# A change to a kernel

A Trainium2 kernel in raw Bass. Each change is traced through the code before it is run; then its result is given, and at the end why.

## The inputs

From the reference program:

~~~python
kernel_name = 'mk_lm_tower_d1_tok_ids768_r4_317f6e'
~~~

The reference program's inputs, by name, type and shape:

~~~text
x: int32 [16, 128]
mask_BS_i1_0: int32 [16, 128]
L0_tok_tok_table: float32 [30522, 192]
L0_tok_seg_table: float32 [2, 192]
L0_tok_pos_table: float32 [128, 192]
L0_tok_gamma: float32 [192]
L0_tok_beta: float32 [192]
L0_attn_qA: float32 [192, 48]
L0_attn_qB: float32 [48, 192]
L0_attn_kA: float32 [192, 48]
L0_attn_kB: float32 [48, 192]
L0_attn_vA: float32 [192, 48]
L0_attn_vB: float32 [48, 192]
L0_attn_o_w: float32 [192, 192]
L0_ffn_w_fc: float32 [768, 192]
L0_ffn_b_fc: float32 [768]
L0_ffn_w_proj: float32 [192, 768]
L0_ffn_b_proj: float32 [192]
L0_ffn_alpha_e: float32 [3]
L0_ffn_alpha_r: float32 [3]
~~~

## The kernel

This version passes the check below. Lines that stand in the diff are not repeated here, as marked.

~~~python
import concourse.bass as bass
from concourse import mybir
from contextlib import ExitStack
B, T, D = 16, 128, 192
HEADS, HD = 6, 32
RANK = 48
HID = 768
KH = D // 2
HPB = HEADS // 2
PB = 512
VW = HD + 1
GROUP = 4
NG = B // GROUP
GT = GROUP * T
HC = HID // 128
EPS = 1e-5
MASKED = -1e30
SCALE = float(HD) ** -0.5
# ... lines 19 to 26 stand in the diff
    fp32, bf16 = mybir.dt.float32, mybir.dt.bfloat16
    ALU, ACT, AX = mybir.AluOpType, mybir.ActivationFunctionType, mybir.AxisListType
    ctx = ExitStack()
    with ctx:
        def sb(name, shape, dt=fp32):
            return ctx.enter_context(nc.sbuf_tensor(name, shape, dt))
        def sem(name):
            return ctx.enter_context(nc.semaphore(name))
        ids_sb = sb("ids_sb", [T, B], mybir.dt.int32)
        seg_i = sb("seg_i", [T, B], mybir.dt.int32)
        seg_f = sb("seg_f", [T, B])
        seg_rows = sb("seg_rows", [T, 2 * D])
        seg_diff = sb("seg_diff", [T, D])
        pos_sb = sb("pos_sb", [T, D])
        gamma_sb = sb("gamma_sb", [T, D])
        beta_sb = sb("beta_sb", [T, D])
        projA = sb("projA", [RANK, 3 * D])
        projB = sb("projB", [RANK, 3 * D])
        wqkv = sb("wqkv", [KH, 2 * 3 * D])
        wo_sb = sb("wo_sb", [KH, 2 * D])
        fc_raw = sb("fc_raw", [KH, 2 * HID])
        w0 = sb("w0", [KH, 2 * HID])
        proj_raw = sb("proj_raw", [128, HC * D])
        w1 = sb("w1", [128, HC * D])
        bfc_sb = sb("bfc_sb", [128, HC])
        b0 = sb("b0", [128, HC])
        bproj_sb = sb("bproj_sb", [T, D])
        b1 = sb("b1", [T, D])
        alphas = sb("alphas", [NC9, 2])
        m_in_sb = sb("m_in_sb", [NC9, D])
        m_out_sb = sb("m_out_sb", [NC9, HID])
        mix = sb("mix", [NC9, D + 1])
        ones9 = sb("ones9", [NC9, T])
        cos_sb = sb("cos_sb", [T, HD])
        sin_sb = sb("sin_sb", [T, HD])
        ident = sb("ident", [128, 128])
        ident_b = sb("ident_b", [128, 128], bf16)
        causal = sb("causal", [128, T], bf16)
        half_neg = sb("half_neg", [T, 1])
        eps_sb = sb("eps_sb", [T, 1])
        H = sb("H", [T, B * D])
        seg_add = sb("seg_add", [T, D])
        emb_sum = sb("emb_sum", [T, D])
        bn = [sb(f"bn{k}", [T, 6]) for k in range(3)]
        mv = [sb(f"mv{k}", [T, 2]) for k in range(3)]
        ve = [sb(f"ve{k}", [T, 1]) for k in range(3)]
        rstd = [sb(f"rstd{k}", [T, 1]) for k in range(3)]
        x1 = sb("x1", [T, D])
        x1T = sb("x1T", [KH, 2 * T])
        cos_part = sb("cos_part", [T, 2 * D])
        sin_part = sb("sin_part", [T, 2 * D])
        qk = sb("qk", [T, 2 * D])
        qkT = sb("qkT", [KH, 4 * T])
        vaug = sb("vaug", [T, B * HEADS * VW])
        smax = sb("smax", [T, HEADS])
        nmax = sb("nmax", [T, HEADS])
        p = sb("p", [T, HEADS * T])
        pT = sb("pT", [T, HEADS * T])
        rsum = sb("rsum", [T, HEADS])
        o = sb("o", [T, D])
        oT = sb("oT", [KH, 2 * T])
        x2 = sb("x2", [T, D])
        x2T = sb("x2T", [KH, 2 * B * T])
        hT = sb("hT", [128, HC * GT])
        def pb(name, banks=1):
            return ctx.enter_context(nc.psum_tensor(name, [128, banks * PB], fp32))
        ps_qk, ps_v, ps_pv, ps_ow, ps_x = (pb(f"ps_{n}")[:, :] for n in ("qk", "v", "pv", "ow", "x"))
        ps_s = pb("ps_s", HPB)
        s_bank = [ps_s[:, j * PB:(j + 1) * PB] for j in range(HPB)]
        s_all = ps_s[:, :].rearrange("p (j n) -> p j n", j=HPB)[:, :, 0:2 * T]
        ps_w = [ps_qk, ps_v, *s_bank, ps_pv]
        ps_c = [ps_ow, ps_x]
        ps_h = [ps_x, *s_bank[:2]]
        ps_y = [ps_qk, ps_v, ps_pv, ps_ow]
        ids_in = sem("ids_in")
        emb_in = sem("emb_in")
        attn_in = sem("attn_in")
        rope_in = sem("rope_in")
        ffn_in = sem("ffn_in")
        tok_in = [sem(f"tok_in{b}") for b in range(B)]
        tok_rows = sem("tok_rows")
        pool_c = sem("pool_c")
        consts_done = sem("consts_done")
        seg_done = sem("seg_done")
        wqkv_ps = sem("wqkv_ps")
        wqkv_done = sem("wqkv_done")
        mix_done = sem("mix_done")
        coef_ps = sem("coef_ps")
        coef_used = sem("coef_used")
        emb_done = sem("emb_done")
        stats = [sem(f"stats{k}") for k in range(3)]
        rstd_done = [sem(f"rstd_done{k}") for k in range(3)]
        ve_done = [sem(f"ve_done{k}") for k in range(3)]
        bn_done = [sem(f"bn_done{k}") for k in range(3)]
        seg_added = sem("seg_added")
        emb_summed = sem("emb_summed")
        scaled = sem("scaled")
        h1_done = sem("h1_done")
        rope_parts = sem("rope_parts")
        smax_done = sem("smax_done")
        rsum_done = sem("rsum_done")
        norm0_done = sem("norm0_done")
        h0_done = sem("h0_done")
        x1_done = sem("x1_done")
        x1T_ps = sem("x1T_ps")
        x1T_done = sem("x1T_done")
        qk_ps = sem("qk_ps")
        v_ps = sem("v_ps")
        v_done = sem("v_done")
        qk_done = sem("qk_done")
        qkT_ps = sem("qkT_ps")
        qkT_done = sem("qkT_done")
        s_ps = sem("s_ps")
        max_done = sem("max_done")
        p_done = sem("p_done")
        pT_ps = sem("pT_ps")
        pT_done = sem("pT_done")
        pv_ps = sem("pv_ps")
        o_done = sem("o_done")
        oT_ps = sem("oT_ps")
        oT_done = sem("oT_done")
        ow_ps = sem("ow_ps")
        x2_done = sem("x2_done")
        x2T_ps = sem("x2T_ps")
        x2T_done = sem("x2T_done")
        res_done = sem("res_done")
        h_ps = sem("h_ps")
        h_done = sem("h_done")
        h_used = sem("h_used")
        y_done = sem("y_done")
        stored = sem("stored")
# ... lines 158 to 166 stand in the diff
                step(t)
        def wait_apart(eng, sem, count):
            if not isinstance(count, int):
                eng.wait_ge(sem, 1)
            eng.wait_ge(sem, count)
        def is_row(t, d):
            return not isinstance(t, int) or 0 <= t - d < B
        def later(t, d=0):
            return not isinstance(t, int) or t - d >= 1
        @block.sync
        def _(sp):
            sp.dma_start(ids_sb[:, :], ids).then_inc(ids_in, 16)
            sp.dma_start(seg_i[:, :], seg).then_inc(emb_in, 16)
            sp.dma_start(seg_rows[:, :], seg_table.partition_broadcast(T)).then_inc(emb_in, 16)
            sp.dma_start(pos_sb[:, :], pos_table).then_inc(emb_in, 16)
            sp.dma_start(gamma_sb[:, :], gamma.partition_broadcast(T)).then_inc(emb_in, 16)
            sp.dma_start(beta_sb[:, :], beta.partition_broadcast(T)).then_inc(emb_in, 16)
            sp.dma_start(cos_sb[:, :], rope_cos).then_inc(rope_in, 16)
            sp.dma_start(sin_sb[:, :], rope_sin).then_inc(rope_in, 16)
            for b in range(B):
                sp.wait_ge(tok_in[b], 16)
                sp.sem_inc(tok_rows, 1)
            with sp.Fori(0, NG) as g:
                sp.wait_ge(y_done, g * GROUP + GROUP)
                sp.dma_start(out[bass.ts(g, GROUP), :, :].rearrange("b t d -> t b d"),
                             H[:, bass.ts(g, GROUP * D)].rearrange("t (b d) -> t b d", d=D))\
                  .then_inc(stored, 16)
            sp.wait_ge(stored, 16 * NG)
# ... lines 195 to 204 stand in the diff
            pool.memset(vaug[:, :], 1.0).then_inc(pool_c, 1)
            pool.memset(half_neg[:, :], -0.5).then_inc(pool_c, 1)
            pool.memset(eps_sb[:, :], EPS).then_inc(pool_c, 1)
            pool.memset(ones9[:, :], 1.0).then_inc(pool_c, 1)
            pool.wait_ge(pool_c, 7)
            for m in (ident, ident_b):
                pool.affine_select(out=m[:, :], in_=m[:, :], compare_op=ALU.not_equal, fill=1.0, base=0,
                                   pattern=[[-1, 128]], channel_multiplier=1).then_inc(consts_done, 1)
            pool.affine_select(out=causal[:, :], in_=causal[:, :], compare_op=ALU.is_ge, fill=MASKED, base=0,
                               pattern=[[-1, T]], channel_multiplier=1).then_inc(consts_done, 1)
            pool.wait_ge(seg_done, 3)
            def inv_std(k, b):
                wait_apart(pool, stats[k], b + 1)
                pool.tensor_tensor(ve[k][:, :], mv[k][:, 1:2], eps_sb[:, :], ALU.add).then_inc(ve_done[k], 1)
                pool.wait_ge(ve_done[k], b + 1)
# ... lines 220 to 225 stand in the diff
                                       seg_f[:, bass.ds(b, 1)].to_broadcast([T, D]), ALU.mult)\
                        .then_inc(seg_added, 1)
                    wait_apart(pool, seg_added, b + 1)
                    pool.tensor_tensor(emb_sum[:, :], seg_add[:, :], pos_sb[:, :], ALU.add)\
                        .then_inc(emb_summed, 1)
# ... lines 231 to 250 stand in the diff
            act.dma_start(projB[:, :], qkvB).then_inc(attn_in, 16)
            act.dma_start(wo_sb[:, :].rearrange("p (c n) -> p c n", c=2),
                          o_w.rearrange("(c p) n -> p c n", p=KH)).then_inc(attn_in, 16)
            act.dma_start(alphas[:, 0:1], alpha_e).then_inc(ffn_in, 16)
            act.dma_start(alphas[:, 1:2], alpha_r).then_inc(ffn_in, 16)
            act.dma_start(m_in_sb[:, :], m_in).then_inc(ffn_in, 16)
            act.dma_start(m_out_sb[:, :], m_out).then_inc(ffn_in, 16)
            act.dma_start(fc_raw[:, :].rearrange("p (c n) -> p c n", c=2),
                          w_fc.rearrange("(c p) n -> p c n", p=KH)).then_inc(ffn_in, 16)
            act.dma_start(proj_raw[:, :].rearrange("p (c n) -> p c n", c=HC),
                          w_proj.rearrange("(c p) n -> p c n", p=128)).then_inc(ffn_in, 16)
            act.dma_start(bfc_sb[:, :], b_fc).then_inc(ffn_in, 16)
            act.dma_start(bproj_sb[:, :], b_proj.partition_broadcast(T)).then_inc(ffn_in, 16)
            for n in range(6):
                act.wait_ge(wqkv_ps, n + 1)
                c, j = n % 2, n // 2
                act.copy(wqkv[:, c * 3 * D + j * D:c * 3 * D + (j + 1) * D], ps_w[n][0:KH, 0:D])\
                   .then_inc(wqkv_done, 1)
# ... lines 269 to 303 stand in the diff
                if is_row(t, LAG_S):
                    b = t - LAG_S
                    act.wait_ge(max_done, b + 1)
                    if later(t, LAG_S):
                        act.wait_ge(pT_ps, b)
                    for h in range(HEADS):
                        e = act.activation(p[:, h * T:(h + 1) * T],
# ... lines 311 to 316 stand in the diff
                if later(g, 0):
                    act.wait_ge(h_used, (g - 1) * HC + m + 1)
                act.activation(hT[:, m * GT:(m + 1) * GT], ps_h[m % 3][:, :], ACT.Gelu_apprx_tanh,
                               bias=b0[:, m:m + 1]).then_inc(h_done, 1)
            for m in range(HC):
                gelu(0, m)
            with act.Fori(1, NG) as g:
                for m in range(HC):
                    gelu(g, m)
        @block.vector
        def _(dve):
            dve.wait_ge(emb_in, 5 * 16)
            dve.tensor_copy(seg_f[:, :], seg_i[:, :]).then_inc(seg_done, 1)
# ... lines 330 to 354 stand in the diff
                wait_apart(dve, bn_done[k], b + 1)
                dve.bn_aggr(mv[k][:, :], bn[k][:, :]).then_inc(stats[k], 1)
            def normalize(k, b, dst, x, done):
                dve.wait_ge(rstd_done[k], b + 1)
# ... lines 359 to 380 stand in the diff
                    sp3 = sin_part[:, :].rearrange("p (h e) -> p h e", e=HD)
                    half = HD // 2
                    dve.wait_ge(qk_ps, b + 1)
                    if later(t, 0):
                        dve.wait_ge(qk_done, b)
                    dve.tensor_tensor(cos_part[:, :].rearrange("p (h e) -> p h e", e=HD), q3,
                                      cos_sb[:, :].unsqueeze(1).to_broadcast([T, 2 * HEADS, HD]), ALU.mult)\
                       .then_inc(rope_parts, 1)
                    dve.tensor_tensor(sp3[:, :, 0:half], q3[:, :, half:HD],
                                      sin_sb[:, 0:half].unsqueeze(1).to_broadcast([T, 2 * HEADS, half]),
                                      ALU.mult).then_inc(rope_parts, 1)
                    dve.tensor_tensor(sp3[:, :, half:HD], q3[:, :, 0:half],
                                      sin_sb[:, half:HD].unsqueeze(1).to_broadcast([T, 2 * HEADS, half]),
                                      ALU.mult).then_inc(rope_parts, 1)
                    dve.wait_ge(rope_parts, 3 * b + 3)
                    if later(t, 0):
                        dve.wait_ge(qkT_ps, b)
                    dve.tensor_tensor(qk[:, :], cos_part[:, :], sin_part[:, :], ALU.add).then_inc(qk_done, 1)
                if is_row(t, LAG_S):
                    b = t - LAG_S
                    dve.wait_ge(s_ps, b + 1)
                    dve.tensor_reduce(smax[:, :].rearrange("p (j c) -> p j c", c=2),
                                      s_all.rearrange("p j (c k) -> p j c k", k=T), AX.X, ALU.max)\
                       .then_inc(smax_done, 1)
                    dve.wait_ge(smax_done, b + 1)
                    if later(t, LAG_S):
                        dve.wait_ge(p_done, b)
                    dve.tensor_scalar(nmax[:, :], smax[:, :], -SCALE, None, ALU.mult).then_inc(max_done, 1)
                if is_row(t, LAG_PV):
                    b = t - LAG_PV
                    pv3 = ps_pv[:, 0:HEADS * VW].rearrange("p (h e) -> p h e", e=VW)
                    dve.wait_ge(pv_ps, b + 1)
                    dve.reciprocal(rsum[:, :].unsqueeze(2), pv3[:, :, HD:VW]).then_inc(rsum_done, 1)
                    dve.wait_ge(rsum_done, b + 1)
                    if later(t, LAG_PV):
                        dve.wait_ge(oT_ps, b)
# ... lines 417 to 444 stand in the diff
        def _(pe):
            pe.wait_ge(attn_in, 3 * 16)
            for n in range(6):
# ... lines 448 to 528 stand in the diff
                    if later(t, LAG_S):
                        pe.wait_ge(pT_done, b)
                    for c in range(2):
                        for j in range(HPB):
                            pe.matmul(s_bank[j][:, c * T:(c + 1) * T], ident_b[:, :], causal[:, :],
                                      start=True, stop=False)
                        for j in range(HPB):
                            part = slice(j * HD, (j + 1) * HD)
                            mm = pe.matmul(s_bank[j][:, c * T:(c + 1) * T], qkT[part, c * T:(c + 1) * T],
# ... lines 538 to 543 stand in the diff
                    pe.wait_ge(v_done, b + 1)
                    if later(t, LAG_PV):
                        pe.wait_ge(oT_done, b)
                    for h in range(HEADS):
                        s = 2 * (h % HPB) + h // HPB
                        mm = pe.matmul(ps_pv[:, h * VW:(h + 1) * VW], pT[:, s * T:(s + 1) * T],
# ... lines 550 to 556 stand in the diff
                    pe.wait_ge(h_done, n - 2)
                for c in range(2):
                    mm = pe.matmul(ps_h[m % 3][:, :], w0[:, c * HID + m * 128:c * HID + (m + 1) * 128],
                                   x2T[:, bass.ds(g * GT + c * (B * T), GT)], start=(c == 0), stop=(c == 1))
                mm.then_inc(h_ps, 1)
            def result(g, m):
                pe.wait_ge(h_done, g * HC + m + 1)
                if m == 0 and later(g, 0):
                    pe.wait_ge(y_done, g * GROUP)
                for r in range(GROUP):
                    mm = pe.matmul(ps_y[r][:, 0:D], hT[:, m * GT + r * T:m * GT + (r + 1) * T],
                                   w1[:, m * D:(m + 1) * D], start=(m == 0), stop=(m == HC - 1))
                mm.then_inc(h_used, 1)
            for m in range(HC):
                hidden(0, m, m)
            def overlapped(g):
                for m in range(HC):
                    hidden(g + 1, m, (g + 1) * HC + m)
                    result(g, m)
            overlapped(0)
            with pe.Fori(1, NG - 1) as g:
                overlapped(g)
            for m in range(HC):
                result(NG - 1, m)
def kernel(**inputs):
    import numpy as np
    import concourse.bacc as bacc
    from concourse.bass_utils import run_bass_kernel_spmd
    a = {k: np.asarray(v) for k, v in inputs.items()}
    t = lambda k: a[k].T
    f = np.float32
    inv = f(1.0) / np.power(f(10000.0), np.arange(0, HD, 2, dtype=f) / f(HD))
    angle = np.outer(np.arange(T, dtype=f), inv).astype(f)
    cos, sin = np.cos(angle).astype(f), np.sin(angle).astype(f)
    arrays = {
        "ids": t("x"),
        "seg": t("mask_BS_i1_0"),
        "tok_table": a["L0_tok_tok_table"],
        "seg_table": a["L0_tok_seg_table"].reshape(-1),
        "pos_table": a["L0_tok_pos_table"][:T],
        "gamma": a["L0_tok_gamma"],
        "beta": a["L0_tok_beta"],
        "qkvA": np.concatenate([t("L0_attn_qA"), t("L0_attn_kA"), t("L0_attn_vA")], axis=1),
        "qkvB": np.concatenate([a["L0_attn_qB"], a["L0_attn_kB"], a["L0_attn_vB"]], axis=1),
        "o_w": a["L0_attn_o_w"],
        "w_fc": t("L0_ffn_w_fc"),
        "b_fc": a["L0_ffn_b_fc"].reshape(HC, 128).T,
        "w_proj": t("L0_ffn_w_proj"),
        "b_proj": a["L0_ffn_b_proj"],
        "alpha_e": np.repeat(a["L0_ffn_alpha_e"], len(RATIOS))[:, None],
        "alpha_r": np.tile(a["L0_ffn_alpha_r"], len(EMBEDS))[:, None],
        "m_in": np.array([[d < e for d in range(D)] for e in EMBEDS for _ in RATIOS], dtype=f),
        "m_out": np.array([[h < r * e for h in range(HID)] for e in EMBEDS for r in RATIOS], dtype=f),
        "rope_cos": np.concatenate([cos, cos], axis=1),
        "rope_sin": np.concatenate([-sin, sin], axis=1),
    }
    arrays = {k: np.ascontiguousarray(v) for k, v in arrays.items()}
    nc = bacc.Bacc("TRN2", target_bir_lowering=False, num_devices=1)
    args = [nc.dram_tensor(f"in_{k}", v.shape, mybir.dt.from_np(v.dtype), kind="ExternalInput").ap()
            for k, v in arrays.items()]
    out = nc.dram_tensor("out_0", (B, T, D), mybir.dt.float32, kind="ExternalOutput").ap()
    lm_layer(nc, *args, out)
    r = run_bass_kernel_spmd(nc, [{f"in_{k}": v for k, v in arrays.items()}], core_ids=[0])
    return r.results[0]["out_0"]
~~~

## The check

Each version is built for the chip and then run in the instruction-level simulator with its race detector on. The run must end, and the outputs must be finite and agree with the reference within bounds. A version can fail by a data race, a semaphore race, a deadlock, NaN or inf, wrong values, a read of memory that it has not written, or a refusal by the build. The simulator fills memory that was never written with NaN and refuses most reads of bytes that still belong to an earlier tile.

## Change 1, to the kernel above

~~~diff
--- before.py
+++ after.py
@@ -19,8 +19,10 @@
 EMBEDS, RATIOS = (96, 144, 192), (2, 3, 4)
 NC9 = len(EMBEDS) * len(RATIOS)
 LAG_S, LAG_PV, LAG_OW, LAG_X2 = 1, 2, 3, 4
-LEAD_EMB, LEAD_LN0, LEAD_LN1 = 3, 2, 1
+LEAD_EMB, LEAD_ST0, LEAD_LN0, LEAD_LN1 = 4, 3, 2, 1
 FIRST, LAST = -LEAD_EMB, B - 1 + LAG_X2
+COEF_STEPS = {0: range(0, 3), 1: range(3, 7), 2: range(7, 4 + HC + 1)}
+AHEAD = 3
 STEADY = (LAG_X2 + 1, B - LEAD_EMB)
 def lm_layer(nc, ids, seg, tok_table, seg_table, pos_table, gamma, beta, qkvA, qkvB, o_w,
              w_fc, b_fc, w_proj, b_proj, alpha_e, alpha_r, m_in, m_out, rope_cos, rope_sin, out):
@@ -158,9 +160,11 @@
         block = ctx.enter_context(nc.Block())
         def row(t, b):
             return t[:, bass.ts(b, D)]
-        def pipeline(eng, step):
+        def pipeline(eng, step, after=None):
             for t in range(FIRST, STEADY[0]):
                 step(t)
+                if after:
+                    after(t)
             with eng.Fori(STEADY[0], STEADY[1]) as t:
                 step(t)
             for t in range(STEADY[1], LAST + 1):
@@ -195,10 +199,12 @@
         @block.gpsimd
         def _(pool):
             pool.wait_ge(ids_in, 16)
-            for b in range(B):
+            def gather(b):
                 pool.indirect_dma_start(out=row(H, b), out_offset=None, in_=tok_table,
                                         in_offset=bass.IndirectOffsetOnAxis(ap=ids_sb[:, b:b + 1], axis=0))\
                     .then_inc(tok_in[b], 16)
+            for b in range(AHEAD):
+                gather(b)
             pool.memset(ident[:, :], 0.0).then_inc(pool_c, 1)
             pool.memset(ident_b[:, :], 0.0).then_inc(pool_c, 1)
             pool.memset(causal[:, :], 0.0).then_inc(pool_c, 1)
@@ -220,6 +226,14 @@
                 pool.tensor_tensor(rstd[k][:, :], ve[k][:, :], half_neg[:, :], ALU.pow)\
                     .then_inc(rstd_done[k], 1)
             def step(t):
+                if is_row(t, -LEAD_LN0):
+                    b = t + LEAD_LN0
+                    wait_apart(pool, norm0_done, b + 1)
+                    pool.tensor_tensor(row(H, b), row(H, b), gamma_sb[:, :], ALU.mult).then_inc(scaled, 1)
+                    wait_apart(pool, scaled, b + 1)
+                    pool.tensor_tensor(row(H, b), row(H, b), beta_sb[:, :], ALU.add).then_inc(h0_done, 1)
+                if is_row(t, -LEAD_ST0):
+                    inv_std(0, t + LEAD_ST0)
                 if is_row(t, -LEAD_EMB):
                     b = t + LEAD_EMB
                     pool.tensor_tensor(seg_add[:, :], seg_diff[:, :],
@@ -231,20 +245,19 @@
                     wait_apart(pool, emb_summed, b + 1)
                     pool.wait_ge(tok_rows, b + 1)
                     pool.tensor_tensor(row(H, b), row(H, b), emb_sum[:, :], ALU.add).then_inc(emb_done, 1)
-                    inv_std(0, b)
+                if is_row(t, LAG_OW):
+                    inv_std(2, t - LAG_OW)
                 if is_row(t, -LEAD_LN0):
-                    b = t + LEAD_LN0
-                    wait_apart(pool, norm0_done, b + 1)
-                    pool.tensor_tensor(row(H, b), row(H, b), gamma_sb[:, :], ALU.mult).then_inc(scaled, 1)
-                    wait_apart(pool, scaled, b + 1)
-                    pool.tensor_tensor(row(H, b), row(H, b), beta_sb[:, :], ALU.add).then_inc(h0_done, 1)
-                    inv_std(1, b)
-                if is_row(t, LAG_OW):
-                    b = t - LAG_OW
-                    inv_std(2, b)
-                    wait_apart(pool, x2_done, b + 1)
-                    pool.tensor_tensor(row(H, b), row(H, b), b1[:, :], ALU.add).then_inc(res_done, 1)
-            pipeline(pool, step)
+                    inv_std(1, t + LEAD_LN0)
+            def more_rows(t):
+                for b in range(AHEAD + (t - FIRST) * 2, min(AHEAD + (t - FIRST) * 2 + 2, B)):
+                    gather(b)
+            pipeline(pool, step, more_rows)
+            with pool.Fori(0, NG) as g:
+                wait_apart(pool, x2_done, g * GROUP + GROUP)
+                rows = H[:, bass.ts(g, GROUP * D)].rearrange("t (b d) -> t b d", d=D)
+                pool.tensor_tensor(rows, rows, b1[:, :].unsqueeze(1).to_broadcast([T, GROUP, D]), ALU.add)\
+                    .then_inc(res_done, 1)
         @block.scalar
         def _(act):
             act.dma_start(projA[:, :], qkvA).then_inc(attn_in, 16)
@@ -269,35 +282,6 @@
             def step(t):
                 if is_row(t, 0):
                     b = t
-                    act.wait_ge(x1T_ps, b + 1)
-                    if later(t, 0):
-                        act.wait_ge(v_ps, b)
-                    act.copy(x1T[:, :], ps_v[0:KH, 0:2 * T]).then_inc(x1T_done, 1)
-                if is_row(t, LAG_S):
-                    b = t - LAG_S
-                    act.wait_ge(qkT_ps, b + 1)
-                    if later(t, LAG_S):
-                        act.wait_ge(s_ps, b)
-                    act.copy(qkT[:, :], ps_qk[0:KH, 0:4 * T]).then_inc(qkT_done, 1)
-                if is_row(t, LAG_OW):
-                    b = t - LAG_OW
-                    act.wait_ge(oT_ps, b + 1)
-                    if later(t, LAG_OW):
-                        act.wait_ge(ow_ps, b)
-                    act.copy(oT[:, :], ps_pv[0:KH, 0:2 * T]).then_inc(oT_done, 1)
-                if is_row(t, LAG_X2):
-                    b = t - LAG_X2
-                    act.wait_ge(x2T_ps, b + 1)
-                    act.copy(x2T[:, :].rearrange("p (c n) -> p c n", c=2)[:, :, bass.ts(b, T)],
-                             ps_ow[0:KH, 0:2 * T].rearrange("p (c n) -> p c n", c=2)).then_inc(x2T_done, 1)
-                if is_row(t, LAG_PV):
-                    b = t - LAG_PV
-                    act.wait_ge(pT_ps, b + 1)
-                    if later(t, LAG_PV):
-                        act.wait_ge(pv_ps, b)
-                    act.copy(pT[:, :].rearrange("p (j n) -> p j n", j=HPB), s_all).then_inc(pT_done, 1)
-                if is_row(t, 0):
-                    b = t
                     act.wait_ge(v_ps, b + 1)
                     act.copy(vaug[:, bass.ts(b, HEADS * VW)].rearrange("p (h e) -> p h e", e=VW)[:, :, 0:HD],
                              ps_v[:, 0:D].rearrange("p (h e) -> p h e", e=HD)).then_inc(v_done, 1)
@@ -311,6 +295,35 @@
                                            s_bank[h // 2][:, (h % 2) * T:(h % 2 + 1) * T],
                                            ACT.Exp, bias=nmax[:, h:h + 1], scale=SCALE)
                     e.then_inc(p_done, 1)
+                if is_row(t, -LEAD_LN1):
+                    b = t + LEAD_LN1
+                    act.wait_ge(x1T_ps, b + 1)
+                    if later(t, -LEAD_LN1):
+                        act.wait_ge(qk_ps, b)
+                    act.copy(x1T[:, :], ps_v[0:KH, 0:2 * T]).then_inc(x1T_done, 1)
+                if is_row(t, 0):
+                    b = t
+                    act.wait_ge(qkT_ps, b + 1)
+                    if later(t):
+                        act.wait_ge(s_ps, b)
+                    act.copy(qkT[:, :], ps_qk[0:KH, 0:4 * T]).then_inc(qkT_done, 1)
+                if is_row(t, LAG_S):
+                    b = t - LAG_S
+                    act.wait_ge(pT_ps, b + 1)
+                    if later(t, LAG_S):
+                        act.wait_ge(pv_ps, b)
+                    act.copy(pT[:, :].rearrange("p (j n) -> p j n", j=HPB), s_all).then_inc(pT_done, 1)
+                if is_row(t, LAG_PV):
+                    b = t - LAG_PV
+                    act.wait_ge(oT_ps, b + 1)
+                    if later(t, LAG_PV):
+                        act.wait_ge(ow_ps, b)
+                    act.copy(oT[:, :], ps_pv[0:KH, 0:2 * T]).then_inc(oT_done, 1)
+                if is_row(t, LAG_X2):
+                    b = t - LAG_X2
+                    act.wait_ge(x2T_ps, b + 1)
+                    act.copy(x2T[:, :].rearrange("p (c n) -> p c n", c=2)[:, :, bass.ts(b, T)],
+                             ps_ow[0:KH, 0:2 * T].rearrange("p (c n) -> p c n", c=2)).then_inc(x2T_done, 1)
             pipeline(act, step)
             def gelu(g, m):
                 act.wait_ge(h_ps, g * HC + m + 1)
@@ -330,25 +343,6 @@
             dve.tensor_tensor(pos_sb[:, :], pos_sb[:, :], seg_rows[:, 0:D], ALU.add).then_inc(seg_done, 1)
             dve.tensor_tensor(seg_diff[:, :], seg_rows[:, D:2 * D], seg_rows[:, 0:D], ALU.subtract)\
                .then_inc(seg_done, 1)
-            dve.wait_ge(ffn_in, 8 * 16)
-            dve.tensor_scalar(mix[:, 0:D], m_in_sb[:, :], alphas[:, 0:1], alphas[:, 1:2], ALU.mult, ALU.mult)\
-               .then_inc(mix_done, 1)
-            dve.tensor_tensor(mix[:, D:D + 1], alphas[:, 0:1], alphas[:, 1:2], ALU.mult).then_inc(mix_done, 1)
-            for n in range(4):
-                dve.wait_ge(coef_ps, n + 1)
-                k, w = n, HID // 2
-                dve.tensor_tensor(w0[:, k * w:(k + 1) * w], fc_raw[:, k * w:(k + 1) * w],
-                                  ps_c[n % 2][0:KH, 0:w], ALU.mult).then_inc(coef_used, 1)
-            for m in range(HC):
-                n = 4 + m
-                dve.wait_ge(coef_ps, n + 1)
-                dve.tensor_tensor(w1[:, m * D:(m + 1) * D], proj_raw[:, m * D:(m + 1) * D],
-                                  ps_c[n % 2][:, 0:D], ALU.mult)
-                dve.tensor_tensor(b0[:, m:m + 1], bfc_sb[:, m:m + 1], ps_c[n % 2][:, D:D + 1], ALU.mult)\
-                   .then_inc(coef_used, 1)
-            n = 4 + HC
-            dve.wait_ge(coef_ps, n + 1)
-            dve.tensor_tensor(b1[:, :], bproj_sb[:, :], ps_c[n % 2][:, 0:D], ALU.mult).then_inc(coef_used, 1)
             dve.wait_ge(rope_in, 2 * 16)
             def layer_stats(k, b, x):
                 dve.bn_stats(bn[k][:, :], x).then_inc(bn_done[k], 1)
@@ -359,22 +353,25 @@
                 dve.tensor_scalar(dst, x, mv[k][:, 0:1], rstd[k][:, 0:1], ALU.subtract, ALU.mult)\
                    .then_inc(done, 1)
             def step(t):
+                if is_row(t, -LEAD_LN0):
+                    b = t + LEAD_LN0
+                    normalize(0, b, row(H, b), row(H, b), norm0_done)
+                if is_row(t, LAG_X2):
+                    b = t - LAG_X2
+                    if later(t, LAG_X2):
+                        dve.wait_ge(x2T_ps, b)
+                    normalize(2, b, x2[:, :], row(H, b), x2_done)
                 if is_row(t, -LEAD_LN1):
                     b = t + LEAD_LN1
                     if later(t, -LEAD_LN1):
                         dve.wait_ge(x1T_ps, b)
                     normalize(1, b, x1[:, :], row(H, b), x1_done)
-                if is_row(t, -LEAD_LN0):
-                    b = t + LEAD_LN0
-                    normalize(0, b, row(H, b), row(H, b), norm0_done)
-                if is_row(t, LAG_OW):
-                    b = t - LAG_OW
-                    dve.wait_ge(ow_ps, b + 1)
-                    dve.tensor_tensor(row(H, b), row(H, b), ps_ow[:, 0:D], ALU.add).then_inc(h1_done, 1)
-                    wait_apart(dve, h1_done, b + 1)
-                    if later(t, LAG_OW):
-                        dve.wait_ge(x2_done, b)
-                    layer_stats(2, b, row(H, b))
+                if is_row(t, -LEAD_ST0):
+                    b = t + LEAD_ST0
+                    wait_apart(dve, emb_done, b + 1)
+                    if later(t, -LEAD_ST0):
+                        dve.wait_ge(norm0_done, b)
+                    layer_stats(0, b, row(H, b))
                 if is_row(t, 0):
                     b = t
                     q3 = ps_qk[:, 0:2 * D].rearrange("p (h e) -> p h e", e=HD)
@@ -417,28 +414,48 @@
                     dve.tensor_tensor(o[:, :].rearrange("p (h e) -> p h e", e=HD), pv3[:, :, 0:HD],
                                       rsum[:, :].unsqueeze(2).to_broadcast([T, HEADS, HD]), ALU.mult)\
                        .then_inc(o_done, 1)
-                if is_row(t, -LEAD_EMB):
-                    b = t + LEAD_EMB
-                    wait_apart(dve, emb_done, b + 1)
-                    if later(t, -LEAD_EMB):
-                        dve.wait_ge(norm0_done, b)
-                    layer_stats(0, b, row(H, b))
+                if is_row(t, LAG_OW):
+                    b = t - LAG_OW
+                    dve.wait_ge(ow_ps, b + 1)
+                    dve.tensor_tensor(row(H, b), row(H, b), ps_ow[:, 0:D], ALU.add).then_inc(h1_done, 1)
+                    wait_apart(dve, h1_done, b + 1)
+                    if later(t, LAG_OW):
+                        dve.wait_ge(x2_done, b)
+                    layer_stats(2, b, row(H, b))
                 if is_row(t, -LEAD_LN0):
                     b = t + LEAD_LN0
                     wait_apart(dve, h0_done, b + 1)
                     if later(t, -LEAD_LN0):
                         dve.wait_ge(x1_done, b)
                     layer_stats(1, b, row(H, b))
-                if is_row(t, LAG_OW):
-                    b = t - LAG_OW
-                    if later(t, LAG_OW):
-                        dve.wait_ge(x2T_ps, b)
-                    normalize(2, b, x2[:, :], row(H, b), x2_done)
-            pipeline(dve, step)
+            def mix_weights(t):
+                if t == FIRST:
+                    dve.wait_ge(ffn_in, 8 * 16)
+                    dve.tensor_scalar(mix[:, 0:D], m_in_sb[:, :], alphas[:, 0:1], alphas[:, 1:2],
+                                      ALU.mult, ALU.mult).then_inc(mix_done, 1)
+                    dve.tensor_tensor(mix[:, D:D + 1], alphas[:, 0:1], alphas[:, 1:2], ALU.mult)\
+                       .then_inc(mix_done, 1)
+                for n in COEF_STEPS.get(t, ()):
+                    dve.wait_ge(coef_ps, n + 1)
+                    src = ps_c[n % 2]
+                    if n < 4:
+                        w = slice(n * HID // 2, (n + 1) * HID // 2)
+                        dve.tensor_tensor(w0[:, w], fc_raw[:, w], src[0:KH, 0:HID // 2], ALU.mult)\
+                           .then_inc(coef_used, 1)
+                    elif n < 4 + HC:
+                        m = n - 4
+                        w = slice(m * D, (m + 1) * D)
+                        dve.tensor_tensor(w1[:, w], proj_raw[:, w], src[:, 0:D], ALU.mult)
+                        dve.tensor_tensor(b0[:, m:m + 1], bfc_sb[:, m:m + 1], src[:, D:D + 1], ALU.mult)\
+                           .then_inc(coef_used, 1)
+                    else:
+                        dve.tensor_tensor(b1[:, :], bproj_sb[:, :], src[:, 0:D], ALU.mult)\
+                           .then_inc(coef_used, 1)
+            pipeline(dve, step, mix_weights)
             with dve.Fori(0, NG) as g:
                 dve.wait_ge(h_used, g * HC + HC)
+                dve.wait_ge(res_done, g + 1)
                 for r in range(GROUP):
-                    dve.wait_ge(res_done, g * GROUP + r + 1)
                     x = H[:, bass.ds(g * (GROUP * D) + r * D, D)]
                     dve.tensor_tensor(x, x, ps_y[r][:, 0:D], ALU.add).then_inc(y_done, 1)
         @block.tensor
@@ -448,81 +465,22 @@
                 c, j = n % 2, n // 2
                 pe.matmul(ps_w[n][0:KH, 0:D], projA[:, j * D + c * KH:j * D + (c + 1) * KH],
                           projB[:, j * D:(j + 1) * D], start=True, stop=True).then_inc(wqkv_ps, 1)
-            pe.wait_ge(mix_done, 2)
             pe.wait_ge(consts_done, 3)
-            w = HID // 2
-            for n in range(4 + HC + 1):
-                if n >= 2:
-                    pe.wait_ge(coef_used, n - 1)
-                dst = ps_c[n % 2]
-                if n < 4:
-                    c, k = n // 2, n % 2
-                    mm = pe.matmul(dst[0:KH, 0:w], mix[:, c * KH:(c + 1) * KH], m_out_sb[:, k * w:(k + 1) * w],
-                                   start=True, stop=True)
-                elif n < 4 + HC:
-                    m = n - 4
-                    mm = pe.matmul(dst[:, 0:D + 1], m_out_sb[:, m * 128:(m + 1) * 128], mix[:, :],
-                                   start=True, stop=True)
-                else:
-                    mm = pe.matmul(dst[:, 0:D], ones9[:, :], mix[:, 0:D], start=True, stop=True)
-                mm.then_inc(coef_ps, 1)
             pe.wait_ge(wqkv_done, 6)
             def step(t):
                 if is_row(t, 0):
                     b = t
-                    pe.wait_ge(x1_done, b + 1)
-                    if later(t, 0):
-                        pe.wait_ge(v_done, b)
+                    pe.wait_ge(x1T_done, b + 1)
                     for c in range(2):
-                        mm = pe.transpose(ps_v[0:KH, c * T:(c + 1) * T], x1[:, c * KH:(c + 1) * KH], ident[:, :])
-                    mm.then_inc(x1T_ps, 1)
-                if is_row(t, LAG_S):
-                    b = t - LAG_S
-                    pe.wait_ge(qk_done, b + 1)
-                    for c in range(4):
-                        mm = pe.transpose(ps_qk[0:KH, c * T:(c + 1) * T], qk[:, c * KH:(c + 1) * KH], ident[:, :])
-                    mm.then_inc(qkT_ps, 1)
-                if is_row(t, LAG_OW):
-                    b = t - LAG_OW
-                    pe.wait_ge(o_done, b + 1)
-                    for c in range(2):
-                        mm = pe.transpose(ps_pv[0:KH, c * T:(c + 1) * T], o[:, c * KH:(c + 1) * KH], ident[:, :])
-                    mm.then_inc(oT_ps, 1)
-                if is_row(t, LAG_X2):
-                    b = t - LAG_X2
-                    pe.wait_ge(x2_done, b + 1)
-                    for c in range(2):
-                        mm = pe.transpose(ps_ow[0:KH, c * T:(c + 1) * T], x2[:, c * KH:(c + 1) * KH], ident[:, :])
-                    mm.then_inc(x2T_ps, 1)
-                if is_row(t, LAG_PV):
-                    b = t - LAG_PV
-                    pe.wait_ge(p_done, b + 1)
-                    for h in range(HEADS):
-                        mm = pe.transpose(s_bank[h // 2][:, (h % 2) * T:(h % 2 + 1) * T],
-                                          p[:, h * T:(h + 1) * T], ident[:, :])
-                    mm.then_inc(pT_ps, 1)
-                if is_row(t, LAG_OW):
-                    b = t - LAG_OW
-                    pe.wait_ge(oT_done, b + 1)
-                    if later(t, LAG_OW):
-                        pe.wait_ge(x2T_done, b)
-                    for c in range(2):
-                        mm = pe.matmul(ps_ow[:, 0:D], oT[:, c * T:(c + 1) * T], wo_sb[:, c * D:(c + 1) * D],
-                                       start=(c == 0), stop=(c == 1))
-                    mm.then_inc(ow_ps, 1)
-                if is_row(t, 0):
-                    b = t
-                    pe.wait_ge(x1T_done, b + 1)
+                        mm = pe.matmul(ps_v[:, 0:D], x1T[:, c * T:(c + 1) * T],
+                                       wqkv[:, c * 3 * D + 2 * D:(c + 1) * 3 * D], start=(c == 0), stop=(c == 1))
+                    mm.then_inc(v_ps, 1)
                     if later(t, 0):
                         pe.wait_ge(qkT_done, b)
                     for c in range(2):
                         mm = pe.matmul(ps_qk[:, 0:2 * D], x1T[:, c * T:(c + 1) * T],
                                        wqkv[:, c * 3 * D:c * 3 * D + 2 * D], start=(c == 0), stop=(c == 1))
                     mm.then_inc(qk_ps, 1)
-                    for c in range(2):
-                        mm = pe.matmul(ps_v[:, 0:D], x1T[:, c * T:(c + 1) * T],
-                                       wqkv[:, c * 3 * D + 2 * D:(c + 1) * 3 * D], start=(c == 0), stop=(c == 1))
-                    mm.then_inc(v_ps, 1)
                 if is_row(t, LAG_S):
                     b = t - LAG_S
                     pe.wait_ge(qkT_done, b + 1)
@@ -538,6 +496,15 @@
                                            qkT[part, (2 + c) * T:(3 + c) * T], start=False,
                                            stop=True)
                     mm.then_inc(s_ps, 1)
+                if is_row(t, LAG_OW):
+                    b = t - LAG_OW
+                    pe.wait_ge(oT_done, b + 1)
+                    if later(t, LAG_X2):
+                        pe.wait_ge(x2T_done, b - 1)
+                    for c in range(2):
+                        mm = pe.matmul(ps_ow[:, 0:D], oT[:, c * T:(c + 1) * T], wo_sb[:, c * D:(c + 1) * D],
+                                       start=(c == 0), stop=(c == 1))
+                    mm.then_inc(ow_ps, 1)
                 if is_row(t, LAG_PV):
                     b = t - LAG_PV
                     pe.wait_ge(pT_done, b + 1)
@@ -550,7 +517,63 @@
                                        vaug[:, bass.ds(b * (HEADS * VW) + h * VW, VW)], start=True, stop=True,
                                        skip_group_check=True)
                     mm.then_inc(pv_ps, 1)
-            pipeline(pe, step)
+                if is_row(t, 0):
+                    b = t
+                    pe.wait_ge(qk_done, b + 1)
+                    for c in range(4):
+                        mm = pe.transpose(ps_qk[0:KH, c * T:(c + 1) * T], qk[:, c * KH:(c + 1) * KH], ident[:, :])
+                    mm.then_inc(qkT_ps, 1)
+                if is_row(t, -LEAD_LN1):
+                    b = t + LEAD_LN1
+                    pe.wait_ge(x1_done, b + 1)
+                    if later(t, -LEAD_LN1):
+                        pe.wait_ge(v_done, b)
+                    for c in range(2):
+                        mm = pe.transpose(ps_v[0:KH, c * T:(c + 1) * T], x1[:, c * KH:(c + 1) * KH], ident[:, :])
+                    mm.then_inc(x1T_ps, 1)
+                if is_row(t, LAG_PV):
+                    b = t - LAG_PV
+                    pe.wait_ge(o_done, b + 1)
+                    for c in range(2):
+                        mm = pe.transpose(ps_pv[0:KH, c * T:(c + 1) * T], o[:, c * KH:(c + 1) * KH], ident[:, :])
+                    mm.then_inc(oT_ps, 1)
+                if is_row(t, LAG_X2):
+                    b = t - LAG_X2
+                    pe.wait_ge(x2_done, b + 1)
+                    if not isinstance(b, int) or b + 1 < B:
+                        pe.wait_ge(h1_done, b + 2)
+                    else:
+                        pe.wait_ge(x2T_done, b)
+                    for c in range(2):
+                        mm = pe.transpose(ps_ow[0:KH, c * T:(c + 1) * T], x2[:, c * KH:(c + 1) * KH], ident[:, :])
+                    mm.then_inc(x2T_ps, 1)
+                if is_row(t, LAG_S):
+                    b = t - LAG_S
+                    pe.wait_ge(p_done, b + 1)
+                    for h in range(HEADS):
+                        mm = pe.transpose(s_bank[h // 2][:, (h % 2) * T:(h % 2 + 1) * T],
+                                          p[:, h * T:(h + 1) * T], ident[:, :])
+                    mm.then_inc(pT_ps, 1)
+            def coefficients(t):
+                for n in COEF_STEPS.get(t, ()):
+                    pe.wait_ge(mix_done, 2)
+                    if n >= 2:
+                        pe.wait_ge(coef_used, n - 1)
+                    dst = ps_c[n % 2]
+                    if n < 4:
+                        c, k, w = n // 2, n % 2, HID // 2
+                        mm = pe.matmul(dst[0:KH, 0:w], mix[:, c * KH:(c + 1) * KH],
+                                       m_out_sb[:, k * w:(k + 1) * w], start=True, stop=True)
+                    elif n < 4 + HC:
+                        m = n - 4
+                        mm = pe.matmul(dst[:, 0:D + 1], m_out_sb[:, m * 128:(m + 1) * 128], mix[:, :],
+                                       start=True, stop=True)
+                    else:
+                        mm = pe.matmul(dst[:, 0:D], ones9[:, :], mix[:, 0:D], start=True, stop=True)
+                    mm.then_inc(coef_ps, 1)
+                if t == LAG_OW - 1:
+                    pe.wait_ge(coef_used, 4 + HC + 1)
+            pipeline(pe, step, coefficients)
             pe.wait_ge(x2T_done, B)
             def hidden(g, m, n):
                 if not isinstance(n, int) or n >= 3:
~~~

### Trace

1. Hunks in order. Constants: `LEAD_EMB` 4, new `LEAD_ST0` 3, `COEF_STEPS`, `AHEAD`, so FIRST = -4, STEADY = (5, 12), LAST = 19. `pipeline` gains `after`, called in the prologue only. Pool: gathers split, step reordered, `inv_std(0)` one step after the embedding add, and the b1 add moved to a Fori over groups (`res_done` now 4 increments). ACT: copies reordered; x1T moves to row t+1, qkT to t, pT to t-1, oT to t-2. DVE: step reordered, coefficient work moved to `mix_weights`, final loop waits `res_done` g+1. PE: matmuls first, transposes last, each transpose one step earlier; the ps_ow waits are rewritten; coefficients moved into `coefficients(t)`.

2. Do the gathers cover all rows? Rows 0-2 go first, then `more_rows(t)` at t=-4 issues 3 and 4, and t=2 issues 15. Pool step t adds row t+4 after `tok_rows` t+5: row 0 at -4, row 6 at 2, each gathered earlier. SP waits each `tok_in[b]` before `sem_inc`. The H rows are therefore landed before the add.

3. Do the coefficients deadlock? HC = 6, so n runs 0-2, 3-6, 7-10 at t = 0, 1, 2. DVE does mix at t=-4 and increments `mix_done` twice. At t=0 PE finishes its step needing, of DVE, only step-0 work (`x1_done` 2, `qk_done` 1), then issues n=0, 1, and n=2 after `coef_used` 1, which DVE gives in `mix_weights(0)`. Of PE, DVE step 1 needs only step 1 and earlier. At t = 2 = LAG_OW-1 PE executes `pe.wait_ge(coef_used, 4 + HC + 1)`, 11 increments, so ps_ow and ps_x are drained before row 0's ow matmul at t=3.

4. Cross-engine progress at a middle trip, t=8. Pool starts with `norm0_done` row 10; DVE's first act is normalize(0, 10), needing rstd0 of row 10, done in Pool step 7 (t+3). normalize(2, 4) needs rstd2 row 4, Pool step 7 (t-3). normalize(1, 9) needs rstd1 row 9, Pool step 7 (t+2). PE opens with `x1T_done` 9, from ACT step 7. Scores of row 7 need qkT row 7, ACT step 7. ow of row 5 needs oT row 5, ACT step 7. pv of row 6 needs pT row 6, ACT step 7. ACT's x1T row 9 needs PE's transpose after `v_done` 9, which is ACT's first copy of this step. No cycle appears.

5. Single-buffer statistics: could Pool overwrite rstd0 while DVE reads it? `inv_std(0, b)` waits `stats[0]` b+1, and DVE's stats wait `norm0_done` b first. `stats[2]` follows `x2_done` b and `stats[1]` follows `x1_done` b likewise. seg_add and emb_sum reuse: the next write in Pool follows a stats0 wait whose DVE producer waited `emb_done`. These hold.

6. PSUM banks other than ps_ow. ps_v: v matmul row t after `x1T_done` t+1; transpose of row t+1 after `v_done` t+1. ps_qk: matmul after `qkT_done` t; transpose after `qk_done` t+1, which follows DVE's three reads by `rope_parts`. ps_s: scores after `pT_done`; transposes after `p_done`, after the reduce by `max_done`. ps_pv: pv row t-2 after `oT_done` t-2; transpose after `o_done`. SBUF x1T is overwritten after `qk_ps` b, and v precedes qk on PE. All ordered.

7. ps_ow now. Writers: ow matmul of row t-3 and x2 transpose of row t-4. Readers: DVE `dve.tensor_tensor(row(H, b), row(H, b), ps_ow[:, 0:D], ALU.add).then_inc(h1_done, 1)` and the ACT copy. The transpose waits `h1_done` b+2, which covers the ow of row b+1 in the same step. The ow matmul waits `oT_done` b+1, then `if later(t, LAG_X2): pe.wait_ge(x2T_done, b - 1)`.
 - t=5: b=2, `x2T_done` 1; that x2T row 0 transpose in step 4 waited `h1_done` 2. Ordered.
 - t=18: b=15, `x2T_done` 14. Ordered. t=19: b=15 transposes with `x2T_done` 15, and step 18 (b=14) had waited `h1_done` 16. Ordered.
 - t=3: b=0, first ow, bank drained by step 3.
 - t=4: b=1, `later(4, 4)` is 4-4 >= 1, false: no wait. No x2 transpose ran at t=3, since t-4 = -1 is not a row, so no `h1_done` wait has been met by PE either.

8. Question: is DVE's h1 read for row 0 (DVE step 3) ordered before PE's ow matmul for row 1 (PE step 4) some other way? DVE step 3 order: normalize0 row 5, normalize1 row 4, stats0 row 6, rope row 3, smax/nmax row 2, o of row 1, then h1 of row 0. PE's route to the matmul: in step 3, `x1_done` 5, `qk_done` 4, `o_done` 2, `p_done` 3; in step 4, `x1T_done` 5, `qkT_done` 4, `pT_done` 3, `oT_done` 2. Each traces to DVE work of step 3 that precedes h1 in the queue: x1 row 4, rope row 3, nmax row 2, o row 1. The `x1_done` 5 route through Pool uses `stats[1]` of row 4, in DVE step 2.

9. Could ACT carry it? oT row 1 in ACT step 3 waits `oT_ps` 2 and `act.wait_ge(ow_ps, b)` with b=1, which says PE wrote row 0's product, not that DVE read it. ACT's other step-3 waits are `v_ps`, `max_done` 3, `x1T_ps`, `qkT_ps`, `pT_ps`. None comes after h1. The removed `if later(t, LAG_OW): pe.wait_ge(x2T_done, b)` had covered row 1; its replacement skips exactly that row. DVE could still be in or before the read when PE writes the same ps_ow columns 0:192. The Trainium skill's PSUM page says TensorE writing a bank that VectorE reads is not arbitrated and needs a semaphore by bank and quadrant.

10. Tail: Pool's group add waits `x2_done` 4, 8, 12, 16, after normalize read those rows; DVE waits `res_done` g+1, then adds ps_y; SP stores after `y_done` 4g+4. The broadcast b1 operand is in SBUF on Pool, shape [T, 4, 192], legal. b1 was written by DVE before any `x2_done`. hidden starts after `x2T_done` 16.

11. Weighing: no cycle, no illegal operand, no unwritten read. The one gap is ps_ow between h1 of row 0 and ow of row 1. Timing probably favours the read, since PE must first transpose o and go through ACT, so values would likely be right; yet no semaphore orders the pair, on any schedule, and a race detector working from synchronisation should report it. Forecast: a data race on ps_ow at t=4.

Verdict before the run: it fails with a data race (chance of passing: 7 in 100).

### Result

The version failed with a data race.

~~~text
PsumBankConflict: PSUM bank conflict (core 0): PE WRITE(ps_ow) and the earlier DVE READ(ps_ow) both use PSUM bank 3, partitions 0-31, and nothing orders them: the earlier instruction is DVE instruction #84 and engine PE is only synchronized with DVE instructions through #83.
Prior Instruction I-999 : DVE TensorTensor wait:S[ow_ps]>=1 out=[dt.float32@H_set:[[3072, 128], [1, 192]]] in=[dt.float32@H_set:[[3072, 128], [1, 192]], dt.float32@ps_ow_set:[[512, 128], [1, 192]]] op=AluOpType.add  update:S[h1_done]++1
Current Instruction I-1602 :  PE Matmult wait:S[oT_done]>=2 out=[dt.float32@ps_ow_set:[[512, 128], [1, 192]]] in=[dt.float32@wo_sb_set:[[384, 96], [1, 192]], dt.float32@oT_set:[[256, 96], [1, 128]]] start_tensor_calc=True stop_tensor_calc=False tile_size=(128, 128) tile_position=(0, 0) 
~~~

## Trying a fix

Step 8 found it. DVE instruction #84 is the `h1_done` add that reads row 0's `ps_ow`; PE is synchronized only through #83. The writer is row 1's ow matmul, waiting `oT_done` 2. It needs `h1_done` 1, in the branch that `later(t, LAG_X2)` skips.

~~~diff
--- before.py
+++ after.py
@@ -502,4 +502,6 @@
                     if later(t, LAG_X2):
                         pe.wait_ge(x2T_done, b - 1)
+                    elif later(t, LAG_OW):
+                        pe.wait_ge(h1_done, b)
                     for c in range(2):
                         mm = pe.matmul(ps_ow[:, 0:D], oT[:, c * T:(c + 1) * T], wo_sb[:, c * D:(c + 1) * D],
~~~

At t=4, b=1, so PE now waits `h1_done` 1 before it writes `ps_ow`; later rows keep their order through the x2 transpose's wait. DVE's add for row 0 needs only PE work of step 3, so no cycle forms. Its next increment needs `ow_ps` 2, which follows the new wait, so the count is safe. The remaining risk is another fault of the large reordering that this early stop hid. Chance of passing: 87 in 100.

The patched version passed the check.

The pass confirms that a wait for `h1_done` 1 before row 1's matmul closes the race, and that the check finds no second fault behind it; the patched version was not run on a chip. The patch cures the fault. It adds a wait only at t=4. By the same reasoning, a wait for `h1_done` b under `if later(t, LAG_OW):`, beside the kept `pe.wait_ge(x2T_done, b - 1)`, would also serve; that form was not run.

## Why change 1 failed

The deciding rule, on the Trainium skill's PSUM page, is that two engines' accesses to one bank and quadrant need a semaphore. The page adds that the chip does not arbitrate and that colliding reads mostly get wrong data, so a chip is exposed if the two overlap. Before the change, `pe.wait_ge(x2T_done, b)`, with row 0's x2 transpose waiting on `x2_done`, covered this read.

The trace in hindsight. The forecast of a data race was right, and by the true cause. Step 7 found the skipped wait at t=4; steps 8 and 9 decided it by showing that no DVE or ACT chain covers the h1 read.

Step 1 is false in "each transpose one step earlier": the x2 transpose stays at `LAG_X2`; only four kinds move.

Step 9 is false in "ACT's other step-3 waits are `v_ps`, `max_done` 3, `x1T_ps`, `qkT_ps`, `pT_ps`": ACT also waits for `qk_ps` 4, `s_ps` 3 and `pv_ps` 2. All three come from PE, so the conclusion stands.

The result settles the ordering doubt at t=4. Step 11's "values would likely be right" is a guess that no run tested.

To carry over. When a pipeline change replaces a wait on a shared PSUM bank with one whose guard starts a trip later, run the first trips by hand. Check that the first reuse of the bank is still ordered, directly or through a chain of waits, after the other engine's read, and not merely after an earlier instruction on that engine.
